# A change to a kernel

A Trainium2 kernel in Tile for eight cores. Each change is traced through the code before it is run; then its result is given, and at the end why.

## The inputs

From the reference program:

~~~python
kernel_name = 'mk_pixart_seq_d1_seqx_r4_846424'
~~~

The reference program's inputs, by name, type and shape, before any split over the cores:

~~~text
x: bfloat16 [32, 256, 256]
cond_1024: bfloat16 [32, 256]
ctx_1024: bfloat16 [32, 256, 256]
L0_xcond_W_mod: bfloat16 [256, 1536]
L0_xcond_b_mod: bfloat16 [1536]
L0_xcond_W_qkv: bfloat16 [256, 768]
L0_xcond_b_qkv: bfloat16 [768]
L0_xcond_W_proj: bfloat16 [256, 256]
L0_xcond_b_proj: bfloat16 [256]
L0_xcond_W_qc: bfloat16 [256, 256]
L0_xcond_b_qc: bfloat16 [256]
L0_xcond_W_kvc: bfloat16 [256, 512]
L0_xcond_b_kvc: bfloat16 [512]
L0_xcond_W_cproj: bfloat16 [256, 256]
L0_xcond_b_cproj: bfloat16 [256]
L0_xcond_W_mlp1: bfloat16 [256, 1024]
L0_xcond_b_mlp1: bfloat16 [1024]
L0_xcond_W_mlp2: bfloat16 [1024, 256]
L0_xcond_b_mlp2: bfloat16 [256]
~~~

## The kernel

This version passes the check below.

~~~python
import numpy as np
from concourse import bass, mybir
from concourse.kernels.custom_comms.mesh import tile_mesh_allgather_device
BF = mybir.dt.bfloat16
F32 = mybir.dt.float32
ACT = mybir.ActivationFunctionType
ALU = mybir.AluOpType
ET = mybir.EngineType
LN_EPS = 1e-6
NB = 4
EXP_SET = "natural_log_exp_and_others"
GELU_SET = "gelu_apprx_tanh_and_others"
P = "L0_xcond_"
def input_shard_spec():
    s = ("core_a", "core_b", "hbm")
    return {"x": (s, None, None), "ctx_1024": (s, None, None), "cond_1024": (s, None)}
class Kern:
    def __init__(self, tc, ins, outs):
        self.tc, self.nc, self.ins, self.out = tc, tc.nc, ins, outs[0]
    def w(self, name):
        return self.ins[P + name]
    def load_w(self, eng, name, cols=None):
        src = self.w(name)
        K, N = src.shape
        k = K // 128
        t = self.const.tile([128, k, N], BF, name="sb_" + name)
        eng.dma_start(out=t[:], in_=src.rearrange("(k p) n -> p k n", p=128))
        return t
    def setup(self):
        nc, tc, ins = self.nc, self.tc, self.ins
        c = self.const
        nc.scalar.preload_act_table_set(EXP_SET)
        self.ident = c.tile([128, 128], BF, name="ident")
        nc.gpsimd.memset(self.ident[:], 1.0)
        nc.gpsimd.affine_select(out=self.ident[:], in_=self.ident[:], pattern=[[-1, 128]], compare_op=ALU.is_equal, fill=0.0,
                                base=0, channel_multiplier=1)
        self.warm = c.tile([128, 512], BF, name="warm")
        nc.vector.memset(self.warm[:], 0.0)
        self.mhalf = c.tile([128, 2], F32, name="mhalf")
        nc.vector.memset(self.mhalf[:], -0.5)
        self.epsc = c.tile([128, 1], F32, name="epsc")
        nc.vector.memset(self.epsc[:], LN_EPS)
        self.ones = c.tile([1, 256], BF, name="ones")
        nc.vector.memset(self.ones[:], 1.0)
        mk = c.tile([128, 4, 2, 16], BF, name="mk_src")
        nc.vector.memset(mk[:], 0.0)
        nc.vector.memset(mk[:, :, 0, :], 1.0)
        self.mk = mk
        x, ctx, wmod = ins["x"], ins["ctx_1024"], self.w("W_mod")
        x0 = c.tile([128, 1, 2, 256], BF, name="x0")
        xr = c.tile([128, NB - 1, 2, 256], BF, name="xr")
        c0 = c.tile([128, 1, 2, 256], BF, name="c0")
        cr = c.tile([128, NB - 1, 2, 256], BF, name="cr")
        self.x = [x0[:, 0]] + [xr[:, b] for b in range(NB - 1)]
        self.ctx = [c0[:, 0]] + [cr[:, b] for b in range(NB - 1)]
        def tok(src, lo, hi):
            return src[lo:hi].rearrange("b (t p) h -> p b t h", p=128)
        nc.sync.dma_start(out=x0[:], in_=tok(x, 0, 1))
        self.cond = c.tile([2 * NB, 128], BF, name="cond")
        nc.scalar.dma_start(out=self.cond[:], in_=ins["cond_1024"].rearrange("b (k c) -> (b k) c", c=128))
        self.Wmod = c.tile([128, 2, 1536], BF, name="Wmod")
        nc.sync.dma_start(out=self.Wmod[:, :, 0:512], in_=wmod[:, 0:512].rearrange("(k p) n -> p k n", p=128))
        self.rowsA = c.tile([16, 128], BF, name="rowsA")
        nc.scalar.dma_start(out=self.rowsA[0:12, :], in_=self.w("b_mod").rearrange("(r c) -> r c", c=128))
        nc.scalar.dma_start(out=self.rowsA[12:14, :], in_=self.w("b_qkv")[0:256].rearrange("(r c) -> r c", c=128))
        nc.sync.dma_start(out=self.rowsA[14:16, :], in_=self.w("b_qc").rearrange("(r c) -> r c", c=128))
        self.Wqkv = self.load_w(nc.sync, "W_qkv")
        self.brow = {}
        def row(eng, n, lo, hi):
            t = c.tile([1, hi - lo], BF, name=f"row_{n}{lo}")
            eng.dma_start(out=t[:], in_=self.w(n)[lo:hi].unsqueeze(0))
            self.brow[n, lo] = t
        nc.sync.dma_start(out=xr[:], in_=tok(x, 1, NB))
        nc.sync.dma_start(out=self.Wmod[:, :, 512:1536], in_=wmod[:, 512:1536].rearrange("(k p) n -> p k n", p=128))
        self.rowsB = c.tile([12, 128], BF, name="rowsB")
        row(nc.sync, "b_mod", 512, 768)
        row(nc.sync, "b_mod", 1280, 1536)
        row(nc.sync, "b_proj", 0, 256)
        nc.sync.dma_start(out=self.rowsB[0:2, :], in_=self.w("b_qkv")[512:768].rearrange("(r c) -> r c", c=128))
        nc.sync.dma_start(out=self.rowsB[2:4, :], in_=self.w("b_kvc")[256:512].rearrange("(r c) -> r c", c=128))
        nc.sync.dma_start(out=self.rowsB[4:12, :], in_=self.w("b_mlp1").rearrange("(r c) -> r c", c=128))
        self.Wproj = self.load_w(nc.sync, "W_proj")
        self.Wqc = self.load_w(nc.sync, "W_qc")
        nc.sync.dma_start(out=c0[:], in_=tok(ctx, 0, 1))
        self.Wkvc = self.load_w(nc.sync, "W_kvc")
        self.Wcproj = self.load_w(nc.sync, "W_cproj")
        row(nc.sync, "b_cproj", 0, 256)
        self.b2 = c.tile([NB, 256], BF, name="b2")
        nc.sync.dma_start(out=self.b2[:], in_=self.w("b_mlp2")[:].partition_broadcast(NB))
        nc.sync.dma_start(out=cr[:], in_=tok(ctx, 1, NB))
        self.W1 = self.load_w(nc.sync, "W_mlp1")
        self.W2 = self.load_w(nc.sync, "W_mlp2")
        self.vx = {}
        for b in range(NB):
            for a in ("s", "c"):
                t = c.tile([128, 2, 16, 17], BF, name=f"vx{a}{b}")
                nc.gpsimd.memset(t[:, :, :, 16:17], 1.0)
                self.vx[a, b] = t
        self.R = c.tile([128, 2 * NB, 2, 2, 8], F32, name="Rall")
    def masks(self):
        nc, c = self.nc, self.const
        prod = c.tile([128, 128], F32, name="mk_prod")
        nc.vector.tensor_tensor(out=prod[:], in0=self.ident[:], in1=self.mk[:].rearrange("p a b c -> p (a b c)"), op=ALU.mult)
        self.mask = c.tile([128, 2], F32, name="mask")
        nc.vector.reduce_sum(out=self.mask[:, 0:1], in_=prod[:], axis=mybir.AxisListType.X)
        nc.vector.tensor_scalar(out=self.mask[:, 1:2], in0=self.mask[:, 0:1], scalar1=-1.0, scalar2=1.0, op0=ALU.mult, op1=ALU.add)
    def warm_up(self, n):
        ps = self.ps.tile([128, 256], F32, name="pw", tag="ot")
        for _ in range(n):
            self.nc.tensor.matmul(ps[:], lhsT=self.warm[:, 0:128], rhs=self.warm[:, 0:256], start=True, stop=True)
    def silu(self):
        nc, c = self.nc, self.const
        ps = self.ps.tile([128, 2, 256], BF, name="psl", tag="ot")
        cT = ps[:, 0, 0:2 * NB]
        nc.tensor.transpose(cT, self.cond[:], self.ident[0:2 * NB, 0:2 * NB])
        nc.tensor.transpose(ps[:, 0, 16:32], self.rowsA[:], self.ident[0:16, 0:16])
        e = c.tile([128, 2 * NB], F32, name="sl_e")
        nc.scalar.activation(out=e[:], in_=cT, func=ACT.Exp, scale=-1.0)
        nc.vector.tensor_scalar(out=e[:], in0=e[:], scalar1=1.0, scalar2=None, op0=ALU.add)
        nc.vector.reciprocal(out=e[:], in_=e[:])
        self.scT = c.tile([128, NB, 2], BF, name="scT")
        nc.vector.tensor_tensor(out=self.scT[:].rearrange("p b k -> p (b k)"), in0=cT, in1=e[:], op=ALU.mult)
        self.bA = c.tile([128, 16], F32, name="bA")
        nc.vector.tensor_copy(out=self.bA[:], in_=ps[:, 0, 16:32])
    def bias_T(self):
        nc, c = self.nc, self.const
        ps = self.ps.tile([128, 2, 256], BF, name="pbT", tag="ot")
        nc.tensor.transpose(ps[:, 0, 0:12], self.rowsB[:], self.ident[0:12, 0:12])
        self.b1 = c.tile([128, 8], F32, name="b1")
        self.bv = c.tile([128, 4], BF, name="bv")
        nc.vector.tensor_copy(out=self.bv[:], in_=ps[:, 0, 0:4])
        nc.vector.tensor_copy(out=self.b1[:], in_=ps[:, 0, 4:12])
    def mod_cols(self, which):
        nc, c = self.nc, self.const
        base = 0 if which == 0 else 768
        ps = self.ps.tile([128, 256], F32, name="pmod", tag="ot")
        for i in range(4):
            for k in range(2):
                nc.tensor.matmul(ps[:, i * NB:(i + 1) * NB], lhsT=self.Wmod[:, k, base + i * 128: base + (i + 1) * 128],
                                 rhs=self.scT[:, :, k], start=k == 0, stop=k == 1)
        t = c.tile([128, 4, NB], F32, name=f"mod{which}")
        o = base // 128
        nc.vector.tensor_tensor(out=t[:], in0=ps[:, 0:4 * NB].rearrange("p (i b) -> p i b", b=NB),
                                in1=self.bA[:, o:o + 4].unsqueeze(2).to_broadcast([128, 4, NB]), op=ALU.add)
        nc.vector.tensor_scalar(out=t[:, 2:4, :], in0=t[:, 2:4, :], scalar1=1.0, scalar2=None, op0=ALU.add)
        self.mod[which] = t
    def rows_to_all(self, src, n, name):
        d = self.tc.dram_tile([n, src.shape[-1]], BF, name="d_" + name)
        self.nc.sync.dma_start(out=d[:], in_=src)
        return d
    def all_row(self, d, r, name):
        t = self.const.tile([128, d.shape[-1]], BF, name=name)
        self.nc.sync.dma_start(out=t[:], in_=d[r].partition_broadcast(128))
        return t
    def row_mm(self, name, n, terms, bias):
        ps = self.ps.tile([n, 256], F32, name=name, tag="ot")
        for i, (l, r) in enumerate(terms):
            self.nc.tensor.matmul(ps[:], lhsT=l, rhs=r, start=i == 0, stop=False)
        self.nc.tensor.matmul(ps[:], lhsT=self.ones[:, 0:n], rhs=bias, start=False, stop=True)
        return ps
    def gate_rows(self):
        nc, c = self.nc, self.const
        self.rows0 = c.tile([NB, 2, 256], BF, name="rows0")
        self.g0f = c.tile([NB, 256], F32, name="g0f")
        ps = self.row_mm("pg", NB, [(self.scT[:, :, k], self.Wmod[:, k, 512:768]) for k in range(2)], self.brow["b_mod", 512][:])
        nc.vector.tensor_copy(out=self.g0f[:], in_=ps[:])
        nc.gpsimd.tensor_copy(out=self.rows0[:, 0, :], in_=self.g0f[:])
    def gate_rows2(self):
        nc, rows = self.nc, self.rows0
        ps = self.row_mm("pbe", NB, [(self.bv[:, k:k + 1].to_broadcast([128, NB]), self.Wproj[:, k, :]) for k in range(2)],
                         self.brow["b_proj", 0][:])
        nc.vector.tensor_tensor(out=rows[:, 1, :], in0=ps[:], in1=self.g0f[:], op=ALU.mult)
        d = self.rows_to_all(rows[:].rearrange("n a c -> n (a c)"), NB, "rows0")
        self.grow = [self.all_row(d, b, f"grow{b}") for b in range(NB)]
    def gate_apply(self, b):
        nc = self.nc
        g = self.grow[b]
        wg = self.wk.tile([128, 2, 256], BF, name="Wpg", tag="Wpg", bufs=2)
        nc.gpsimd.tensor_tensor(out=wg[:], in0=self.Wproj[:], in1=g[:, 0:256].unsqueeze(1).to_broadcast([128, 2, 256]), op=ALU.mult)
        xb = self.wk.tile([128, 2, 256], F32, name="xb", tag="xb", bufs=2)
        nc.gpsimd.tensor_tensor(out=xb[:], in0=self.x[b], in1=g[:, 256:512].unsqueeze(1).to_broadcast([128, 2, 256]), op=ALU.add)
        self.Wpg[b], self.xb[b] = wg, xb
    def cross_rows(self):
        nc, c = self.nc, self.const
        ps = self.row_mm("pbe", 1, [(self.bv[:, 2 + k:3 + k], self.Wcproj[:, k, :]) for k in range(2)], self.brow["b_cproj", 0][:])
        r = c.tile([1, 256], BF, name="rowc")
        nc.vector.tensor_copy(out=r[:], in_=ps[:])
        self.beffc = self.all_row(self.rows_to_all(r[:], 1, "rowc"), 0, "beffc")
    def mlp_rows(self):
        nc, c = self.nc, self.const
        ps = self.row_mm("pg", NB, [(self.scT[:, :, k], self.Wmod[:, k, 1280:1536]) for k in range(2)], self.brow["b_mod", 1280][:])
        rows = c.tile([NB, 2, 256], BF, name="rows1")
        nc.vector.tensor_copy(out=rows[:, 0, :], in_=ps[:])
        nc.gpsimd.tensor_tensor(out=rows[:, 1, :], in0=self.b2[:], in1=rows[:, 0, :], op=ALU.mult)
        d = self.rows_to_all(rows[:].rearrange("n a c -> n (a c)"), NB, "rows1")
        self.mrow = [self.all_row(d, b, f"mrow{b}") for b in range(NB)]
    def ln_stats(self, src, key, ts=(0, 1)):
        nc, wk = self.nc, self.wk
        if 0 in ts:
            self.lnst[key] = tuple(wk.tile([128, 2, n], F32, name="ln", tag=f"ln{n}", bufs=6) for n in (6, 2, 1))
        st, mv, nm = self.lnst[key]
        for t in ts:
            nc.vector.bn_stats(out=st[:, t, :], in_=src[:, t, :])
        for t in ts:
            nc.vector.bn_aggr(out=mv[:, t, :], in_=st[:, t, :])
        if 1 in ts:
            nc.vector.tensor_scalar(out=nm[:, :, 0], in0=mv[:, :, 0], scalar1=-1.0, scalar2=None, op0=ALU.mult)
    def ln_apply(self, src, key, eng=None, rs_eng=None):
        nc, wk = self.nc, self.wk
        _, mv, nm = self.lnst[key]
        rs = wk.tile([128, 2], F32, name="rs", tag="rs", bufs=6)
        if rs_eng is nc.scalar:
            nc.scalar.activation(out=rs[:], in_=mv[:, :, 1], func=ACT.Ln, bias=self.epsc[:])
            nc.scalar.activation(out=rs[:], in_=rs[:], func=ACT.Exp, scale=-0.5)
        else:
            nc.gpsimd.tensor_scalar(out=rs[:], in0=mv[:, :, 1], scalar1=LN_EPS, scalar2=None, op0=ALU.add)
            nc.gpsimd.tensor_tensor(out=rs[:], in0=rs[:], in1=self.mhalf[:], op=ALU.pow)
        xn = wk.tile([128, 2, 256], BF, name="xn", tag="xn", bufs=6)
        eng = eng or nc.gpsimd
        for t in range(2):
            eng.tensor_scalar(out=xn[:, t, :], in0=src[:, t, :], scalar1=nm[:, t, :], scalar2=rs[:, t:t + 1],
                              op0=ALU.add, op1=ALU.mult)
        self.xn[key] = xn
    def transpose_to(self, key, src, name, mod=None, b=None, bufs=3):
        nc = self.nc
        ps = self.ps.tile([128, 2, 256], BF, name="pT", tag="ot")
        for f in range(2):
            for t in range(2):
                nc.tensor.transpose(ps[:, f, t * 128:(t + 1) * 128], src[:, t, f * 128:(f + 1) * 128], self.ident[:])
        o = self.wk.tile([128, 2, 256], BF, name=name, tag=name, bufs=bufs)
        if mod is None:
            nc.vector.tensor_copy(out=o[:], in_=ps[:])
        else:
            m = self.mod[mod]
            for f in range(2):
                nc.vector.tensor_scalar(out=o[:, f, :], in0=ps[:, f, :], scalar1=m[:, 2 + f, b:b + 1], scalar2=m[:, f, b:b + 1],
                                        op0=ALU.mult, op1=ALU.add)
        self.T[key] = o
    def q_proj(self, key, src, W, col0, bcol):
        nc = self.nc
        q = self.q[key] = self.wk.tile([128, 2, 256], BF, name="qT", tag="qT", bufs=3)
        ps = self.ps.tile([128, 2, 256], F32, name="pq", tag="ot")
        for m in range(2):
            for k in range(2):
                nc.tensor.matmul(ps[:, m, :], lhsT=W[:, k, col0 + m * 128:col0 + (m + 1) * 128], rhs=src[:, k, :], start=k == 0, stop=k == 1)
        for m in range(2):
            b = self.bA[:, bcol + m:bcol + m + 1]
            if key == ("s", 0):
                nc.scalar.activation(out=q[:, m, :], in_=ps[:, m, :], func=ACT.Identity, bias=b)
            else:
                nc.vector.tensor_scalar(out=q[:, m, :], in0=ps[:, m, :], scalar1=b, scalar2=None, op0=ALU.add)
    def k_proj(self, key, src, W, col0):
        nc = self.nc
        a = key[0]
        kz = self.kz[key] = self.wk.tile([128, 2, 512], BF, name="kz", tag="kz" + a, bufs=2 if a == "s" else 4)
        ps = self.ps.tile([128, 512], F32, name="pk", tag="ot")
        for m in range(2):
            for k in range(2):
                nc.tensor.matmul(ps[:, m * 256:(m + 1) * 256], lhsT=W[:, k, col0 + m * 128:col0 + (m + 1) * 128], rhs=src[:, k, :],
                                 start=k == 0, stop=k == 1)
        src, eng = ps, nc.vector
        if a == "c":
            src, eng = self.wk.tile([128, 512], BF, name="kraw", tag="kraw", bufs=2), nc.gpsimd
            nc.vector.tensor_copy(out=src[:], in_=ps[:])
        for par in range(2):
            eng.tensor_scalar(out=kz[:, par, :], in0=src[:], scalar1=self.mask[:, par:par + 1], scalar2=None, op0=ALU.mult)
    def v_proj(self, key, src, W, col0):
        nc = self.nc
        ps = self.ps.tile([128, 2, 256], F32, name="pv", tag="ot")
        for t in range(2):
            for k in range(2):
                nc.tensor.matmul(ps[:, t, :], lhsT=src[:, k, t * 128:(t + 1) * 128], rhs=W[:, k, col0:col0 + 256], start=k == 0, stop=k == 1)
        nc.vector.tensor_copy(out=self.vx[key][:, :, :, 0:16], in_=ps[:].rearrange("p t (h d) -> p t h d", d=16))
    def head_id(self, i):
        f, r = divmod(i, 8)
        par, j = divmod(r, 4)
        return f, par, j
    def scores(self, key, i0, widths):
        nc = self.nc
        q, kz = self.q[key], self.kz[key]
        tiles, where, i = [], {}, i0
        for w in widths:
            ps = self.psc.tile([128, w, 512], F32, name="sc", tag="sc")
            tiles.append((ps, i, w))
            for n in range(w):
                where[i] = ps[:, n]
                i += 1
        for kb in range(2):
            for i in where:
                f, par, j = self.head_id(i)
                nc.tensor.matmul(where[i][:, kb * 256:(kb + 1) * 256],
                                 lhsT=kz[32 * j:32 * j + 32, par, f * 256 + kb * 128:f * 256 + kb * 128 + 128],
                                 rhs=q[32 * j:32 * j + 32, f, :], start=True, stop=True)
        for ps, i, w in tiles:
            pt = self.wk.tile([128, w, 512], BF, name="pt", tag="pt", bufs=12)
            nc.scalar.activation(out=pt[:], in_=ps[:], func=ACT.Exp, scale=0.25)
            for n in range(w):
                self.pt[key, i + n] = pt[:, n]
    def av(self, key, f):
        nc = self.nc
        a, b = key
        o = self.ps.tile([128, 2, 8, 17], F32, name="po", tag="ot")
        for i in range(8 * f, 8 * f + 8):
            _, par, j = self.head_id(i)
            hl = 2 * j + par
            pt = self.pt.pop((key, i))
            for t in range(2):
                for kb in range(2):
                    nc.tensor.matmul(o[:, t, hl, :], lhsT=pt[:, kb * 256 + t * 128:kb * 256 + t * 128 + 128],
                                     rhs=self.vx[key][:, kb, f * 8 + hl, :], start=kb == 0, stop=kb == 1)
        r = self.R[:, (0 if a == "s" else NB) + b, f]
        nc.vector.reciprocal(out=r, in_=o[:, :, :, 16])
        if f == 0:
            self.at[key] = self.wk.tile([128, 2, 256], BF, name="at", tag="at", bufs=3)
        nc.vector.tensor_tensor(out=self.at[key][:, :, f * 128:(f + 1) * 128].rearrange("p t (h d) -> p t h d", d=16),
                                in0=o[:, :, :, 0:16], in1=r.unsqueeze(3).to_broadcast([128, 2, 8, 16]), op=ALU.mult)
    def proj(self, key, nm):
        nc = self.nc
        a, b = key
        W = self.Wpg[b] if a == "s" else self.Wcproj
        src = self.T["at" + a, b]
        ps = self.ps.tile([128, 2, 256], F32, name="pp", tag="ot")
        for t in range(2):
            for k in range(2):
                nc.tensor.matmul(ps[:, t, :], lhsT=src[:, k, t * 128:(t + 1) * 128], rhs=W[:, k, :], start=k == 0, stop=k == 1)
        o = self.wk.tile([128, 2, 256], F32, name=nm, tag=nm, bufs=3 if a == "s" else 2)
        (self.x1 if a == "s" else self.x2)[b] = o
        nc.vector.tensor_tensor(out=o[:], in0=ps[:], in1=(self.xb if a == "s" else self.x1p)[b][:], op=ALU.add)
        self.ln_stats(o, (nm, b))
        self.ln_apply(o, (nm, b), nc.vector if key == ("c", NB - 1) else None)
    def resid(self, key, nm):
        a, b = key
        o = (self.x1 if a == "s" else self.x2)[b]
        p = self.wk.tile([128, 2, 256], F32, name=nm + "p", tag=nm + "p", bufs=4)
        add = self.beffc[:] if a == "s" else self.mrow[b][:, 256:512]
        self.nc.gpsimd.tensor_tensor(out=p[:], in0=o[:], in1=add.unsqueeze(1).to_broadcast([128, 2, 256]), op=ALU.add)
        (self.x1p if a == "s" else self.x2p)[b] = p
    def mlp1(self, bs, g):
        nc = self.nc
        n = len(bs)
        w = 4 // n
        if g == 0:
            for b in bs:
                self.h[b] = self.wk.tile([128, 8, 256], BF, name="hT", tag="hT", bufs=3)
        ps = self.psc.tile([128, 2, 512], F32, name="ph", tag="sc")
        pv = ps[:].rearrange("p a b -> p (a b)").rearrange("p (m i c) -> p m i c", m=w, i=n)
        for mi in range(w):
            m = g * w + mi
            for i, b in enumerate(bs):
                for k in range(2):
                    nc.tensor.matmul(pv[:, mi, i, :], lhsT=self.W1[:, k, m * 128:(m + 1) * 128], rhs=self.T["x2", b][:, k, :],
                                     start=k == 0, stop=k == 1)
                nc.scalar.activation(out=self.h[b][:, m, :], in_=pv[:, mi, i, :], func=ACT.Gelu_apprx_tanh, bias=self.b1[:, m:m + 1])
    def mlp2(self, b, t):
        nc = self.nc
        pv = self.ps.tile([128, 256], F32, name="py", tag="ot")
        for k in range(8):
            nc.tensor.matmul(pv[:], lhsT=self.h[b][:, k, t * 128:(t + 1) * 128], rhs=self.W2[:, k, :], start=k == 0, stop=k == 7)
        y = self.wk.tile([128, 256], F32, name="y0", tag="y0", bufs=4)
        nc.vector.tensor_tensor(out=y[:], in0=pv[:], in1=self.mrow[b][:, 0:256], op=ALU.mult)
        nc.vector.tensor_tensor(out=self.y[:, b, t, :], in0=y[:], in1=self.x2p[b][:, t, :], op=ALU.add)
    def run(self):
        tc, nc = self.tc, self.nc
        for n in "mod Wpg xb lnst xn T q kz pt at x1 x1p x2 x2p h".split():
            setattr(self, n, {})
        self.y = self.const.tile([128, NB, 2, 256], BF, name="yout")
        tasks = []
        def T(name, stages, deps, emit, prio, bank="ot"):
            tasks.append(dict(name=name, stages=stages, deps=deps, emit=emit, prio=prio, bank=bank))
        C = 0.512
        order = [("s", 0), ("s", 1), ("s", 2), ("c", 0), ("s", 3), ("c", 1), ("c", 2), ("c", 3)]
        start = {k: i * 16 for i, k in enumerate(order)}
        load = dict(cond=2600, x0=2300, xr=5800, wmod=3500, wqkv=4700, wmodr=7500, rowsB=8800, wproj=8000, wqc=9800, c0=10200,
                    wkvc=10900, wcproj=11400, cr=12600, w1=14200, w2=15700)
        T("mask", [("DVE", 600)], [], self.masks, -40, None)
        T("warm", [("PE", 2900)], [], lambda: self.warm_up(14), -39)
        T("silu", [("PE", 100), ("ACT", 100), ("DVE", 500)], ["cond"], self.silu, -30)
        T("bT", [("PE", 100), ("DVE", 200)], ["rowsB", "HEAD4"], self.bias_T, 0)
        T("mod0", [("PE", 200), ("DVE", 250)], ["silu", "wmod"], lambda: self.mod_cols(0), -28)
        LN, AP = 960, 1900
        gates = {1: "xT0", 2: "HEAD8", 3: "HEAD32"}
        for b in range(NB):
            pr = start["s", b] - 20
            def lnx(b=b):
                self.ln_stats(self.x[b], ("x", b))
                self.ln_apply(self.x[b], ("x", b), *((nc.vector, nc.scalar) if b == 0 else ()))
            T(f"lnx{b}", [("DVE", LN), ("ACT", 290), ("DVE", 520)] if b == 0 else [("DVE", LN), ("POOL", AP)],
              ["x0"] if b == 0 else ["xr", gates[b]], lnx, pr - (12 if b == 0 else 6), None)
            T(f"xT{b}", [("PE", 512 * C), ("DVE", 640)], [f"lnx{b}", "mod0"], lambda b=b: self.transpose_to(("x", b), self.xn["x", b], "xT", 0, b), pr)
            T(f"ks{b}", [("PE", 1024 * C), ("DVE", 1316)], [f"xT{b}", "wqkv"], lambda b=b: self.k_proj(("s", b), self.T["x", b], self.Wqkv, 256), pr)
            T(f"qs{b}", [("PE", 1024 * C), ("ACT", 540) if b == 0 else ("DVE", 784)], [f"xT{b}", "wqkv"],
              lambda b=b: self.q_proj(("s", b), self.T["x", b], self.Wqkv, 0, 12), pr)
            T(f"vs{b}", [("PE", 1024 * C), ("DVE", 600)], [f"xT{b}", "wqkv"], lambda b=b: self.v_proj(("s", b), self.T["x", b], self.Wqkv, 512), pr + 8)
        T("grow0", [("PE", 768 * C), ("DVE", 330)], ["wmodr", "silu", "HEAD4"], self.gate_rows, 1)
        T("grows", [("PE", 768 * C), ("DVE", 340), ("SP", 5000)], ["bT", "wproj", "grow0", "HEAD4"], self.gate_rows2, 1)
        T("crow", [("PE", 768 * C), ("DVE", 330), ("SP", 5000)], ["bT", "wcproj", "HEAD12"], self.cross_rows, 5)
        T("mrow", [("PE", 768 * C), ("DVE", 330), ("SP", 7000)], ["wmodr", "silu", "HEAD36"], self.mlp_rows, 31)
        T("mod1", [("PE", 200), ("DVE", 250)], ["silu", "wmodr", "HEAD40"], lambda: self.mod_cols(1), 50)
        for b in range(NB):
            T(f"g0{b}", [("POOL", 2200)], ["grows", f"HEAD{start['s', b] + 8}"], lambda b=b: self.gate_apply(b), start["s", b] + 2, None)
            pr = start["c", b] - 14
            def lnc(b=b):
                self.ln_stats(self.ctx[b], ("k", b))
                self.ln_apply(self.ctx[b], ("k", b))
            T(f"lnc{b}", [("DVE", LN), ("POOL", AP)], ["c0" if b == 0 else "cr", f"HEAD{max(start['c', b] - 32, 0)}"], lnc, pr - 6, None)
            T(f"cT{b}", [("PE", 512 * C), ("DVE", 600)], [f"lnc{b}"], lambda b=b: self.transpose_to(("k", b), self.xn["k", b], "cT"), pr)
            T(f"kc{b}", [("PE", 1024 * C), ("DVE", 600), ("POOL", 2100)], [f"cT{b}", "wkvc"], lambda b=b: self.k_proj(("c", b), self.T["k", b], self.Wkvc, 0), pr)
            T(f"vc{b}", [("PE", 1024 * C), ("DVE", 600)], [f"cT{b}", "wkvc"], lambda b=b: self.v_proj(("c", b), self.T["k", b], self.Wkvc, 256), pr + 4)
        for a in "sc":
            for b in range(NB):
                last = (a, b) == ("c", NB - 1)
                pr = start[a, b] + (6 if a == "s" else 10)
                if last:
                    pr = 60
                for f in range(2):
                    T(f"av{a}{b}{f}", [("PE", 840), ("DVE", 500)], [f"E{a}{b}{f * 8 + 7}", f"v{a}{b}"], lambda a=a, b=b, f=f: self.av((a, b), f), pr)
                T(f"aT{a}{b}", [("PE", 512 * C), ("DVE", 600)], [f"av{a}{b}0", f"av{a}{b}1"],
                  lambda a=a, b=b: self.transpose_to(("at" + a, b), self.at[a, b], "aT"), pr)
                nm = "x1" if a == "s" else "x2"
                deps = [f"aT{a}{b}"] + ([f"g0{b}"] if a == "s" else [f"x1p{b}", "wcproj"])
                T(f"{nm}p{b}", [("POOL", 1250)], [f"pj{a}{b}", "crow" if a == "s" else "mrow"], lambda a=a, b=b, nm=nm: self.resid((a, b), nm), pr + 5, None)
                T(f"pj{a}{b}", [("PE", 1024 * C), ("DVE", 610), ("DVE", 890)] + ([("POOL", 850), ("DVE", 640)] if last else [("POOL", AP)]),
                  deps, lambda a=a, b=b, nm=nm: self.proj((a, b), nm), pr)
                md = None if a == "s" else 1
                T(f"{nm}T{b}", [("PE", 512 * C), ("DVE", 620)], [f"pj{a}{b}"] + ([] if a == "s" else ["mod1"]),
                  lambda b=b, nm=nm, md=md: self.transpose_to((nm, b), self.xn[nm, b], nm + "T", md, b), pr)
                if a == "s":
                    T(f"qc{b}", [("PE", 1024 * C), ("DVE", 784)], [f"x1T{b}", "wqc"], lambda b=b: self.q_proj(("c", b), self.T["x1", b], self.Wqc, 0, 14), pr)
        groups = [((0, 1), 112), ((2,), 128), ((3,), 128)]
        gate_at = {}
        for bs, at in groups:
            ng = 4 if len(bs) == 2 else 2
            for g in range(ng):
                T(f"m1{bs[0]}_{g}", [("PE", 2048 * C), ("ACT", 4 * 270)], [f"x2T{b}" for b in bs] + [f"HEAD{at}", "w1", "bT"],
                  lambda bs=bs, g=g: self.mlp1(bs, g), 105 + bs[0], "sc")
            for b in bs:
                for t in range(2):
                    T(f"m2{b}{t}", [("PE", 2048 * C), ("DVE", 670)], [f"m1{bs[0]}_{ng - 1}", f"x2p{b}", "w2"], lambda b=b, t=t: self.mlp2(b, t), 108 + b)
            gate_at.setdefault(at, []).append([f"m1{bs[0]}_{g}" for g in range(ng)])
        with tc.manual_schedule(engines={ET.PE, ET.Activation, ET.DVE, ET.Pool}):
            self.setup()
            self.simulate(tasks, order, gate_at, load)
    def simulate(self, tasks, order, gate_at, load):
        nc = self.nc
        heads = [(k, i) for k in order for i in range(16)]
        NH, LAT = len(heads), 170
        fin = dict(load)
        fin["HEAD0"] = 0
        eng = dict(PE=0.0, DVE=700.0, POOL=1800.0, ACT=1400.0, SP=0.0)
        n = 0
        ring = {"ot": [0.0] * 2, "sc": [0.0] * 3}
        pend = sorted(tasks, key=lambda d: d["prio"])
        gelu_mode = False
        self.log = log = []
        def ready(d):
            r = 0.0
            for nm in d["deps"]:
                if nm not in fin:
                    return None
                r = max(r, fin[nm] + LAT)
            if d["bank"]:
                rg = sorted(ring[d["bank"][:2]])
                r = max(r, rg[0] + LAT)
            return r
        while n < NH or pend:
            t = eng["PE"]
            for m in range(n + 1):
                fin.setdefault(f"HEAD{m}", t)
            tr = None
            if n < NH and not (n in gate_at and any(nm not in fin for g in gate_at[n] for nm in g)):
                (a, b), i = heads[n]
                if f"q{a}{b}" in fin and f"k{a}{b}" in fin:
                    tr = max(fin[f"q{a}{b}"], fin[f"k{a}{b}"], sorted(ring["sc"])[1]) + LAT
            if tr is not None and tr <= t + 50:
                if gelu_mode:
                    nc.scalar.preload_act_table_set(EXP_SET)
                    gelu_mode = False
                    eng["ACT"] += 1300
                self.scores((a, b), i, (2, 2))
                t = eng["PE"] = max(t, tr) + 108 + 270 + 108
                log.append((round(t), f"S{a}{b}:{i}"))
                for w in (2, 2):
                    eng["ACT"] = max(eng["ACT"], t + LAT) + 52 + 426 * w
                    r = ring["sc"]
                    r[r.index(min(r))] = eng["ACT"]
                    for _ in range(w):
                        fin[f"E{a}{b}{i}"] = eng["ACT"]
                        i += 1
                        n += 1
                continue
            best, cand = None, []
            for d in pend:
                r = ready(d)
                if r is None:
                    continue
                e0 = d["stages"][0][0] if d["stages"] else None
                if e0 is None or r <= (t if e0 == "PE" else max(t, eng[e0])) + 30:
                    best = d
                    break
                cand.append(r)
            if best is None:
                nxt = [r for r in cand if r > t] + ([tr] if tr is not None else [])
                assert nxt, ("stuck", t, n, [d["name"] for d in pend])
                gap = min(nxt) - t
                if gap > 300 and min(ring["ot"]) <= t and t > 2000:
                    self.warm_up(int(gap // 200))
                eng["PE"] = min(nxt)
                continue
            d = best
            pend.remove(d)
            if not d["stages"]:
                fin[d["name"]] = max(fin[x] for x in d["deps"])
                continue
            if d["name"].startswith("m1") and not gelu_mode:
                nc.scalar.preload_act_table_set(GELU_SET)
                gelu_mode = True
                eng["ACT"] = max(eng["ACT"], t) + 1300
            e = ready(d) - LAT
            d["emit"]()
            hold = None
            for g, c in d["stages"]:
                if g == "ACT" and d["name"].startswith("m1"):
                    e = eng[g] = max(e + LAT, eng[g] + c)
                else:
                    e += LAT
                    e = eng[g] = max(e, eng[g]) + c
                if g != "PE" and hold is None:
                    hold = e
            if d["bank"]:
                r = ring[d["bank"][:2]]
                r[r.index(min(r))] = e if hold is None else hold
            fin[d["name"]] = e
            log.append((round(t), d["name"]))
        self.est = dict(eng)
def kernel(tc, ins, outs):
    nc = tc.nc
    K = Kern(tc, ins, outs)
    with tc.sbuf_pool(name="const", bufs=1) as const, tc.sbuf_pool(name="wk", bufs=2) as wk:
        K.const, K.wk = const, wk
        with tc.psum_pool(name="psc", bufs=3) as psc, tc.psum_pool(name="ps", bufs=2) as ps:
            K.psc, K.ps = psc, ps
            K.run()
        every = const.tile([128, 8, NB * 512], BF, name="every")
        tile_mesh_allgather_device(tc, every[:], K.y[:].rearrange("p b t h -> p (b t h)"), "R p f -> S p R f",
                                   replica_groups=[list(range(8))])
        ov = outs[0].rearrange("(r b) (t p) h -> p r b t h", r=8, p=128)
        for r in range(8):
            nc.sync.dma_start(out=ov[:, r], in_=every[:, r, :].rearrange("p (b t h) -> p b t h", b=NB, t=2))
~~~

## The check

Each version is built for the chip and then run in the instruction-level simulator with its race detector on. The run must end, and the outputs must be finite and agree with the reference within bounds. A version can fail by a data race, a semaphore race, a deadlock, NaN or inf, wrong values, a read of memory that it has not written, or a refusal by the build. The simulator fills memory that was never written with NaN and refuses most reads of bytes that still belong to an earlier tile. Tile gives a tile its slot at its first write; tiles of one tag take their slots in the order in which the code first writes them, while other ready work may be reordered; a deadlock over slots is found when the kernel is built.

## Change 1, to the kernel above

~~~diff
--- before.py
+++ after.py
@@ -14,6 +14,15 @@
 def input_shard_spec():
     s = ("core_a", "core_b", "hbm")
     return {"x": (s, None, None), "ctx_1024": (s, None, None), "cond_1024": (s, None)}
+class Feat:
+    def __init__(self, tile, dma):
+        self.tile, self.dma = tile, dma
+    def all(self, k):
+        return self.tile[:, :, k, :] if self.dma else self.tile[:, k, :]
+    def tok(self, k, t):
+        return self.tile[:, t, k, :] if self.dma else self.tile[:, k, t * 128:(t + 1) * 128]
+    def like(self, ap):
+        return ap.rearrange("p (t c) -> p t c", t=2) if self.dma else ap
 class Kern:
     def __init__(self, tc, ins, outs):
         self.tc, self.nc, self.ins, self.out = tc, tc.nc, ins, outs[0]
@@ -221,28 +230,40 @@
             eng.tensor_scalar(out=xn[:, t, :], in0=src[:, t, :], scalar1=nm[:, t, :], scalar2=rs[:, t:t + 1],
                               op0=ALU.add, op1=ALU.mult)
         self.xn[key] = xn
-    def transpose_to(self, key, src, name, mod=None, b=None, bufs=3):
-        nc = self.nc
-        ps = self.ps.tile([128, 2, 256], BF, name="pT", tag="ot")
-        for f in range(2):
-            for t in range(2):
-                nc.tensor.transpose(ps[:, f, t * 128:(t + 1) * 128], src[:, t, f * 128:(f + 1) * 128], self.ident[:])
-        o = self.wk.tile([128, 2, 256], BF, name=name, tag=name, bufs=bufs)
-        if mod is None:
-            nc.vector.tensor_copy(out=o[:], in_=ps[:])
+    def transpose_to(self, key, src, name, mod=None, b=None, bufs=2, dma=False):
+        nc = self.nc
+        if dma:
+            o = self.wk.tile([128, 2, 2, 128], BF, name=name, tag=name, bufs=bufs)
+            nc.sync.dma_start_transpose(out=o[:].rearrange("p t f c -> p (t f) c"), in_=src[:].rearrange("p t h -> p (t h)"))
+            ft = Feat(o, True)
+            src_of = ft.all
+            if mod is not None:
+                o = self.wk.tile([128, 2, 2, 128], BF, name=name + "m", tag=name + "m", bufs=bufs)
+                ft = Feat(o, True)
         else:
+            ps = self.ps.tile([128, 2, 256], BF, name="pT", tag="ot")
+            for f in range(2):
+                for t in range(2):
+                    nc.tensor.transpose(ps[:, f, t * 128:(t + 1) * 128], src[:, t, f * 128:(f + 1) * 128], self.ident[:])
+            o = self.wk.tile([128, 2, 256], BF, name=name + "e", tag=name + "e", bufs=1)
+            ft = Feat(o, False)
+            src_of = lambda f: ps[:, f, :]
+            if mod is None:
+                nc.vector.tensor_copy(out=o[:], in_=ps[:])
+        if mod is not None:
             m = self.mod[mod]
             for f in range(2):
-                nc.vector.tensor_scalar(out=o[:, f, :], in0=ps[:, f, :], scalar1=m[:, 2 + f, b:b + 1], scalar2=m[:, f, b:b + 1],
+                nc.vector.tensor_scalar(out=ft.all(f), in0=src_of(f), scalar1=m[:, 2 + f, b:b + 1], scalar2=m[:, f, b:b + 1],
                                         op0=ALU.mult, op1=ALU.add)
-        self.T[key] = o
+        self.T[key] = ft
     def q_proj(self, key, src, W, col0, bcol):
         nc = self.nc
         q = self.q[key] = self.wk.tile([128, 2, 256], BF, name="qT", tag="qT", bufs=3)
         ps = self.ps.tile([128, 2, 256], F32, name="pq", tag="ot")
         for m in range(2):
             for k in range(2):
-                nc.tensor.matmul(ps[:, m, :], lhsT=W[:, k, col0 + m * 128:col0 + (m + 1) * 128], rhs=src[:, k, :], start=k == 0, stop=k == 1)
+                nc.tensor.matmul(src.like(ps[:, m, :]), lhsT=W[:, k, col0 + m * 128:col0 + (m + 1) * 128], rhs=src.all(k),
+                                 start=k == 0, stop=k == 1)
         for m in range(2):
             b = self.bA[:, bcol + m:bcol + m + 1]
             if key == ("s", 0):
@@ -252,11 +273,11 @@
     def k_proj(self, key, src, W, col0):
         nc = self.nc
         a = key[0]
-        kz = self.kz[key] = self.wk.tile([128, 2, 512], BF, name="kz", tag="kz" + a, bufs=2 if a == "s" else 4)
+        kz = self.kz[key] = self.wk.tile([128, 2, 512], BF, name="kz", tag="kz" + a, bufs=3 if a == "s" else 4)
         ps = self.ps.tile([128, 512], F32, name="pk", tag="ot")
         for m in range(2):
             for k in range(2):
-                nc.tensor.matmul(ps[:, m * 256:(m + 1) * 256], lhsT=W[:, k, col0 + m * 128:col0 + (m + 1) * 128], rhs=src[:, k, :],
+                nc.tensor.matmul(src.like(ps[:, m * 256:(m + 1) * 256]), lhsT=W[:, k, col0 + m * 128:col0 + (m + 1) * 128], rhs=src.all(k),
                                  start=k == 0, stop=k == 1)
         src, eng = ps, nc.vector
         if a == "c":
@@ -269,7 +290,7 @@
         ps = self.ps.tile([128, 2, 256], F32, name="pv", tag="ot")
         for t in range(2):
             for k in range(2):
-                nc.tensor.matmul(ps[:, t, :], lhsT=src[:, k, t * 128:(t + 1) * 128], rhs=W[:, k, col0:col0 + 256], start=k == 0, stop=k == 1)
+                nc.tensor.matmul(ps[:, t, :], lhsT=src.tok(k, t), rhs=W[:, k, col0:col0 + 256], start=k == 0, stop=k == 1)
         nc.vector.tensor_copy(out=self.vx[key][:, :, :, 0:16], in_=ps[:].rearrange("p t (h d) -> p t h d", d=16))
     def head_id(self, i):
         f, r = divmod(i, 8)
@@ -292,7 +313,7 @@
                                  lhsT=kz[32 * j:32 * j + 32, par, f * 256 + kb * 128:f * 256 + kb * 128 + 128],
                                  rhs=q[32 * j:32 * j + 32, f, :], start=True, stop=True)
         for ps, i, w in tiles:
-            pt = self.wk.tile([128, w, 512], BF, name="pt", tag="pt", bufs=12)
+            pt = self.wk.tile([128, w, 512], BF, name="pt", tag="pt", bufs=10)
             nc.scalar.activation(out=pt[:], in_=ps[:], func=ACT.Exp, scale=0.25)
             for n in range(w):
                 self.pt[key, i + n] = pt[:, n]
@@ -322,7 +343,7 @@
         ps = self.ps.tile([128, 2, 256], F32, name="pp", tag="ot")
         for t in range(2):
             for k in range(2):
-                nc.tensor.matmul(ps[:, t, :], lhsT=src[:, k, t * 128:(t + 1) * 128], rhs=W[:, k, :], start=k == 0, stop=k == 1)
+                nc.tensor.matmul(ps[:, t, :], lhsT=src.tok(k, t), rhs=W[:, k, :], start=k == 0, stop=k == 1)
         o = self.wk.tile([128, 2, 256], F32, name=nm, tag=nm, bufs=3 if a == "s" else 2)
         (self.x1 if a == "s" else self.x2)[b] = o
         nc.vector.tensor_tensor(out=o[:], in0=ps[:], in1=(self.xb if a == "s" else self.x1p)[b][:], op=ALU.add)
@@ -331,7 +352,7 @@
     def resid(self, key, nm):
         a, b = key
         o = (self.x1 if a == "s" else self.x2)[b]
-        p = self.wk.tile([128, 2, 256], F32, name=nm + "p", tag=nm + "p", bufs=4)
+        p = self.wk.tile([128, 2, 256], F32, name=nm + "p", tag=nm + "p", bufs=3 if a == "s" else 4)
         add = self.beffc[:] if a == "s" else self.mrow[b][:, 256:512]
         self.nc.gpsimd.tensor_tensor(out=p[:], in0=o[:], in1=add.unsqueeze(1).to_broadcast([128, 2, 256]), op=ALU.add)
         (self.x1p if a == "s" else self.x2p)[b] = p
@@ -348,7 +369,8 @@
             m = g * w + mi
             for i, b in enumerate(bs):
                 for k in range(2):
-                    nc.tensor.matmul(pv[:, mi, i, :], lhsT=self.W1[:, k, m * 128:(m + 1) * 128], rhs=self.T["x2", b][:, k, :],
+                    x2 = self.T["x2", b]
+                    nc.tensor.matmul(x2.like(pv[:, mi, i, :]), lhsT=self.W1[:, k, m * 128:(m + 1) * 128], rhs=x2.all(k),
                                      start=k == 0, stop=k == 1)
                 nc.scalar.activation(out=self.h[b][:, m, :], in_=pv[:, mi, i, :], func=ACT.Gelu_apprx_tanh, bias=self.b1[:, m:m + 1])
     def mlp2(self, b, t):
@@ -367,6 +389,11 @@
         tasks = []
         def T(name, stages, deps, emit, prio, bank="ot"):
             tasks.append(dict(name=name, stages=stages, deps=deps, emit=emit, prio=prio, bank=bank))
+        def trans(name, evac, deps, fn, prio, dma):
+            if dma:
+                T(name, [("SP", 1300), (None, 1600)] + ([("DVE", 530)] if evac > 400 else []), deps, lambda: fn(True), prio, None)
+            else:
+                T(name, [("PE", 512 * C), ("DVE", evac)], deps, lambda: fn(False), prio)
         C = 0.512
         order = [("s", 0), ("s", 1), ("s", 2), ("c", 0), ("s", 3), ("c", 1), ("c", 2), ("c", 3)]
         start = {k: i * 16 for i, k in enumerate(order)}
@@ -386,7 +413,7 @@
                 self.ln_apply(self.x[b], ("x", b), *((nc.vector, nc.scalar) if b == 0 else ()))
             T(f"lnx{b}", [("DVE", LN), ("ACT", 290), ("DVE", 520)] if b == 0 else [("DVE", LN), ("POOL", AP)],
               ["x0"] if b == 0 else ["xr", gates[b]], lnx, pr - (12 if b == 0 else 6), None)
-            T(f"xT{b}", [("PE", 512 * C), ("DVE", 640)], [f"lnx{b}", "mod0"], lambda b=b: self.transpose_to(("x", b), self.xn["x", b], "xT", 0, b), pr)
+            trans(f"xT{b}", 640, [f"lnx{b}", "mod0"], lambda dma, b=b: self.transpose_to(("x", b), self.xn["x", b], "xT", 0, b, dma=dma), pr, b > 0)
             T(f"ks{b}", [("PE", 1024 * C), ("DVE", 1316)], [f"xT{b}", "wqkv"], lambda b=b: self.k_proj(("s", b), self.T["x", b], self.Wqkv, 256), pr)
             T(f"qs{b}", [("PE", 1024 * C), ("ACT", 540) if b == 0 else ("DVE", 784)], [f"xT{b}", "wqkv"],
               lambda b=b: self.q_proj(("s", b), self.T["x", b], self.Wqkv, 0, 12), pr)
@@ -403,7 +430,7 @@
                 self.ln_stats(self.ctx[b], ("k", b))
                 self.ln_apply(self.ctx[b], ("k", b))
             T(f"lnc{b}", [("DVE", LN), ("POOL", AP)], ["c0" if b == 0 else "cr", f"HEAD{max(start['c', b] - 32, 0)}"], lnc, pr - 6, None)
-            T(f"cT{b}", [("PE", 512 * C), ("DVE", 600)], [f"lnc{b}"], lambda b=b: self.transpose_to(("k", b), self.xn["k", b], "cT"), pr)
+            trans(f"cT{b}", 331, [f"lnc{b}"], lambda dma, b=b: self.transpose_to(("k", b), self.xn["k", b], "cT", dma=dma), pr, True)
             T(f"kc{b}", [("PE", 1024 * C), ("DVE", 600), ("POOL", 2100)], [f"cT{b}", "wkvc"], lambda b=b: self.k_proj(("c", b), self.T["k", b], self.Wkvc, 0), pr)
             T(f"vc{b}", [("PE", 1024 * C), ("DVE", 600)], [f"cT{b}", "wkvc"], lambda b=b: self.v_proj(("c", b), self.T["k", b], self.Wkvc, 256), pr + 4)
         for a in "sc":
@@ -414,16 +441,17 @@
                     pr = 60
                 for f in range(2):
                     T(f"av{a}{b}{f}", [("PE", 840), ("DVE", 500)], [f"E{a}{b}{f * 8 + 7}", f"v{a}{b}"], lambda a=a, b=b, f=f: self.av((a, b), f), pr)
-                T(f"aT{a}{b}", [("PE", 512 * C), ("DVE", 600)], [f"av{a}{b}0", f"av{a}{b}1"],
-                  lambda a=a, b=b: self.transpose_to(("at" + a, b), self.at[a, b], "aT"), pr)
+                trans(f"aT{a}{b}", 331, [f"av{a}{b}0", f"av{a}{b}1"],
+                      lambda dma, a=a, b=b: self.transpose_to(("at" + a, b), self.at[a, b], "aT", dma=dma), pr, not last)
                 nm = "x1" if a == "s" else "x2"
                 deps = [f"aT{a}{b}"] + ([f"g0{b}"] if a == "s" else [f"x1p{b}", "wcproj"])
-                T(f"{nm}p{b}", [("POOL", 1250)], [f"pj{a}{b}", "crow" if a == "s" else "mrow"], lambda a=a, b=b, nm=nm: self.resid((a, b), nm), pr + 5, None)
+                T(f"{nm}p{b}", [("POOL", 1250)], [f"pj{a}{b}", "crow" if a == "s" else "mrow"] + (["pjc0"] if (a, b) == ("s", 3) else []), lambda a=a, b=b, nm=nm: self.resid((a, b), nm), pr + 5, None)
                 T(f"pj{a}{b}", [("PE", 1024 * C), ("DVE", 610), ("DVE", 890)] + ([("POOL", 850), ("DVE", 640)] if last else [("POOL", AP)]),
                   deps, lambda a=a, b=b, nm=nm: self.proj((a, b), nm), pr)
                 md = None if a == "s" else 1
-                T(f"{nm}T{b}", [("PE", 512 * C), ("DVE", 620)], [f"pj{a}{b}"] + ([] if a == "s" else ["mod1"]),
-                  lambda b=b, nm=nm, md=md: self.transpose_to((nm, b), self.xn[nm, b], nm + "T", md, b), pr)
+                trans(f"{nm}T{b}", 331 if a == "s" else 640, [f"pj{a}{b}"] + ([] if a == "s" else ["mod1"]),
+                      lambda dma, a=a, b=b, nm=nm, md=md: self.transpose_to((nm, b), self.xn[nm, b], nm + "T", md, b, 2 if a == "s" else 3, dma), pr,
+                      not last)
                 if a == "s":
                     T(f"qc{b}", [("PE", 1024 * C), ("DVE", 784)], [f"x1T{b}", "wqc"], lambda b=b: self.q_proj(("c", b), self.T["x1", b], self.Wqc, 0, 14), pr)
         groups = [((0, 1), 112), ((2,), 128), ((3,), 128)]
@@ -493,8 +521,8 @@
                 r = ready(d)
                 if r is None:
                     continue
-                e0 = d["stages"][0][0] if d["stages"] else None
-                if e0 is None or r <= (t if e0 == "PE" else max(t, eng[e0])) + 30:
+                e0 = d["stages"][0][0]
+                if r <= (t if e0 == "PE" else max(t, eng[e0])) + 30:
                     best = d
                     break
                 cand.append(r)
@@ -508,9 +536,6 @@
                 continue
             d = best
             pend.remove(d)
-            if not d["stages"]:
-                fin[d["name"]] = max(fin[x] for x in d["deps"])
-                continue
             if d["name"].startswith("m1") and not gelu_mode:
                 nc.scalar.preload_act_table_set(GELU_SET)
                 gelu_mode = True
@@ -521,10 +546,12 @@
             for g, c in d["stages"]:
                 if g == "ACT" and d["name"].startswith("m1"):
                     e = eng[g] = max(e + LAT, eng[g] + c)
+                elif g is None:
+                    e += c
                 else:
                     e += LAT
                     e = eng[g] = max(e, eng[g]) + c
-                if g != "PE" and hold is None:
+                if g not in ("PE", None) and hold is None:
                     hold = e
             if d["bank"]:
                 r = ring[d["bank"][:2]]
~~~

### Trace

1. Hunks in order.
- `Feat`: two layouts. DMA: [128, t, f, 128]; PE: [128, f, 256].
- `transpose_to`: a `nc.sync.dma_start_transpose` path with tags `name` and `name+"m"`; the PE path takes tag `name+"e"`, bufs=1.
- `q_proj`, `k_proj`, `v_proj`, `proj`, `mlp1`: operands go through `all`, `tok`, `like`.
- Bufs: `kzs` 2→3, `pt` 12→10, `x1p` 4→3.
- `trans` builds tasks with SP and `None` stages; DMA is used for xT1-3, cT0-3, aT except c3, x1T0-3, x2T0-2.
- `x1p3` gains dependency `pjc0`.
- `simulate`: the empty-stage branches go; a `None` stage adds time without an engine.

2. Layout of the DMA result. The source is viewed as [128 tokens, 512], column t*256 + f*128 + p. The output view `"p t f c -> p (t f) c"` has block index j = 2t+f. A blockwise 128×128 transpose gives out[p, j, c] = in[c, 128j+p], so o[p,t,f,c] = src[c, t, 128f+p]. Is that what the readers assume? `all(k)` is `tile[:, :, k, :]`, feature block k over tokens (t, c); `tok(k,t)` is `tile[:, t, k, :]`. Both match the old `src[:, k, t*128+c]`. First block t=0,f=0 is j=0; middle t=0,f=1 is j=1; last t=1,f=1 is j=3. The indices agree.

3. Matmul shapes. For DMA tiles rhs is [128,2,128], step 256 elements between t blocks. `src.like(ps[:, m, :])` turns 256 contiguous floats into [128,2,128]. Output is 256 fp32, 1024 bytes, inside one 2 KiB bank. In `mlp1` group (0,1), `pv[:, mi, i, :]` is 256 wide and both tiles are DMA ones. For b=3 the tile is `Feat(o, False)` and `like` returns the slice. `lhsT=src.tok(k,t)` is 128 contiguous columns in either case. Every former plain index of `self.T` has been converted: q, k, v, proj, mlp1.

4. Legality of the DMA transpose. The Trainium skill's DMA page asks for HWDGE issue, SBUF destination, 2-byte dtype, a partition dimension in multiples of 16, and 32-byte alignment. Here: SP, SBUF tile, BF, 128 partitions, 1024-byte slots. Sources `xn` and `at` are BF tiles of [128,2,256] in SBUF, so no PSUM operand reaches a DMA.

5. Could two transposing streams corrupt each other? The same page names that hazard for different streams. All transposes are on `nc.sync`; the scalar queue carries only ordinary loads. One stream exists. The allgather is a possible remote-write neighbour: its input `K.y` needs every mlp2, hence every local transpose, before this core sends. Arrival from a faster peer depends on lines inside `tile_mesh_allgather_device` that are not printed; Tile does serialize transposes against remote sends.

6. First writers of new tiles. DMA path with `mod`: the DMA writes `o`; `src_of = ft.all` is bound to the first `ft`, since a bound method keeps its object. Then `o` and `ft` are replaced by the "m" tile, and `nc.vector.tensor_scalar(out=ft.all(f), in0=src_of(f)` runs for f=0,1, filling both halves. Without `mod`, `T[key]` is the DMA tile. In the PE path `src_of` reads `ps`, and the lambda is used before `ps` changes. No read precedes a write.

7. Space. Old transposed tags: five of 3×1024 = 15360 bytes. New: xT 2+xTm 2+xTe 1 = 5; cT 2; aT 2+aTe 1 = 3; x1T 2; x2T 3+x2Tm 3+x2Te 1 = 7; total 19 KiB = 19456. Growth 4096. `kzs` adds 2048. `pt` falls by 2×2048 = 4096, `x1p` by 2048. Net is 0 bytes, so the passing footprint is kept.

8. Scheduler bookkeeping. `eng` has "SP". A DMA task's e0 is "SP"; `None` only comes second, where `e += c`. Bank is None, so `hold` does not matter. `fn` is a parameter of each `trans` call, so `lambda: fn(True)` binds correctly. No task has empty stages, so the removed branches were dead.

9. Slots of `x1p`, 3 bufs for four writers. Does x1p3's Pool write stall on x1p0, whose reader is the DVE add in pjc0? The added `["pjc0"]` makes pjc0's emission come first, which closes a Pool cycle.

10. Slots of `pt`: each score group writes 2 tiles, so 10 slots hold 20 heads. Group 6 (heads 20-23) needs the first tile freed by `avs00`. Is that av emitted ahead of it? E7 ends with group 2. The `sc` ring of three lets group 3 go when the first exp of group 2 ends, and each later group about 1808 ns after. From E7 to group 6 is roughly 4.5 µs, of which scores take 2×486 on PE. Work ahead of prio 6 includes xT1/ks1/qs1 at -4, `bT` at 0, vs1 at 4, the row tasks at 1 to 5; ks1 and qs1 must precede group 5 in any case. There is room for an 840 ns av, though `ot` banks held by DVE could narrow it. For a later pair the same count holds: f=0 of the pair must be consumed before head 20 past its start.

11. DMA tags with 2 bufs. cT2 needs kc0 and vc0 done; vc0 has prio 38, kc2 82, and lnc2 is gated by HEAD64. xTm for b=3 needs vs1 (prio 4), while lnx3 waits HEAD32. aT third use needs the first pj, and pj tasks keep aT's order, as s0, s1, s2. x1T2 needs qc0, which has the same priority as x1T0 and is emitted earlier. The SP engine is outside `manual_schedule`'s engine set, so a transpose whose slot is not free need not stand ahead of ready SP work.

12. `qT` keeps 3 bufs while the order of qc and qs may move with the longer DMA latency. qc1 on DVE could wait for s2's last scores, whose exps need `pt` slots and so avs evacuated by DVE. Whether the emission reaches that ring cannot be completed by hand; `kzs` at 3 loosens the neighbouring ring, and the DVE carries fewer evacuations.

13. Weighing. Values, layout, space and operand rules close. The riskiest new access is the 10-slot `pt` ring together with `qT`; the priority order of `av` before later heads is what closes it, by estimate rather than proof. A pass is forecast, with deadlock at build as the main alternative.

Verdict before the run: it passes the check (chance of passing: 75 in 100).

### Result

The version passed the check.

## Why change 1 passed

A near version deadlocked:

~~~text
concourse.bass_interp.DeadlockException: Deadlock detected!
Tile x1p_1121 (needed by I-1122, InstTensorTensor from kernel.py::357) is waiting for a slot of tag 'x1p' (without tag= or offset=, a tile's tag is its name) of pool 'wk' (bufs=2); all of that tag's slots are held by x1p_1034, x1p_699.
If the tiles on a line above must be live at the same time, raise bufs= for their tag or give some of them another tag.
Core 0, ins I-1131, InstTensorScalarPtr from kernel.py::287 deadlocked waiting for instruction I-1122, InstTensorTensor from kernel.py::357 to start in instruction I-1131
[cut]
~~~

From that version to this one:

~~~diff
--- before.py
+++ after.py
@@ -274,5 +274,5 @@
         nc = self.nc
         a = key[0]
-        kz = self.kz[key] = self.wk.tile([128, 2, 512], BF, name="kz", tag="kz" + a, bufs=2 if a == "s" else 4)
+        kz = self.kz[key] = self.wk.tile([128, 2, 512], BF, name="kz", tag="kz" + a, bufs=3 if a == "s" else 4)
         ps = self.ps.tile([128, 512], F32, name="pk", tag="ot")
         for m in range(2):
@@ -314,5 +314,5 @@
                                  rhs=q[32 * j:32 * j + 32, f, :], start=True, stop=True)
         for ps, i, w in tiles:
-            pt = self.wk.tile([128, w, 512], BF, name="pt", tag="pt", bufs=12)
+            pt = self.wk.tile([128, w, 512], BF, name="pt", tag="pt", bufs=10)
             nc.scalar.activation(out=pt[:], in_=ps[:], func=ACT.Exp, scale=0.25)
             for n in range(w):
@@ -353,5 +353,5 @@
         a, b = key
         o = (self.x1 if a == "s" else self.x2)[b]
-        p = self.wk.tile([128, 2, 256], F32, name=nm + "p", tag=nm + "p", bufs=2 if a == "s" else 4)
+        p = self.wk.tile([128, 2, 256], F32, name=nm + "p", tag=nm + "p", bufs=3 if a == "s" else 4)
         add = self.beffc[:] if a == "s" else self.mrow[b][:, 256:512]
         self.nc.gpsimd.tensor_tensor(out=p[:], in0=o[:], in1=add.unsqueeze(1).to_broadcast([128, 2, 256]), op=ALU.add)
@@ -446,5 +446,5 @@
                 nm = "x1" if a == "s" else "x2"
                 deps = [f"aT{a}{b}"] + ([f"g0{b}"] if a == "s" else [f"x1p{b}", "wcproj"])
-                T(f"{nm}p{b}", [("POOL", 1250)], [f"pj{a}{b}", "crow" if a == "s" else "mrow"], lambda a=a, b=b, nm=nm: self.resid((a, b), nm), pr + 5, None)
+                T(f"{nm}p{b}", [("POOL", 1250)], [f"pj{a}{b}", "crow" if a == "s" else "mrow"] + (["pjc0"] if (a, b) == ("s", 3) else []), lambda a=a, b=b, nm=nm: self.resid((a, b), nm), pr + 5, None)
                 T(f"pj{a}{b}", [("PE", 1024 * C), ("DVE", 610), ("DVE", 890)] + ([("POOL", 850), ("DVE", 640)] if last else [("POOL", AP)]),
                   deps, lambda a=a, b=b, nm=nm: self.proj((a, b), nm), pr)
~~~

The tightest place is the Pool queue around tag `x1p`. A slot comes free only when `proj` for the matching cross block has read `self.x1p[b]`. The near version had two slots: the message shows both held while a third `x1p` tile, needed by I-1122, an InstTensorTensor of Pool's add in `resid`, waits. I-1131, an InstTensorScalarPtr at line 287, is queued behind it. Counted from the diff's hunk at line 274, that line is the key-mask multiply in `k_proj`, which runs on Pool for a cross block. So cross work that `resid` does not need stands behind the blocked add in Pool's manual order; the rest of the cycle, back to the `proj` that would free a slot, is not in the printed part of the message.

This version has `bufs=3 if a == "s" else 4`, so x1p0, x1p1 and x1p2 never wait for a slot. The fourth, x1p3, needs x1p0's slot, and `(["pjc0"] if (a, b) == ("s", 3) else [])` has the reader of x1p0 emitted first, so the Pool add stands behind all that its slot release needs. The space for the third slot, and for the third `kzs` slot, comes from `pt` going 12→10: 4096 bytes freed against 2048 plus 2048 between the two versions. Tile's rule, from the message: a tile waits while all slots of its tag are held.

The trace in hindsight. The forecast was right. Step 9 decided it: four writers, three slots, and the `pjc0` dependency; the near run confirms that ring as the danger. Step 7's "Net is 0 bytes" recounts correctly: +4096, +2048, −4096, −2048.

Step 11 is unproved, though not shown false, at "x1T2 needs qc0, which has the same priority as x1T0 and is emitted earlier": `start` is 0 for s0, so both have priority 6 and precede x1T2 at 38 only by priority; the `qc0` dependency also includes `wqc`, and readiness can pass over it, so emission order is likely, not fixed.

Step 13 is false at "the priority order of `av` before later heads is what closes it": `simulate` emits a ready score group before it looks at any task, so `prio` orders tasks only among themselves, and an `av` goes first only while the next heads are not ready. Steps 10 and 12 rested on timing estimates; the pass settles both the `pt` and `qT` doubts for the build. Step 5 left unprinted allgather lines open; a simulator pass is no proof for transposes beside remote writes on a chip.

To carry over. When a manually ordered engine writes a tag with fewer slots than writers, check that each reused slot's last reader, and that reader's own work on the same engine, is emitted before the write that reuses it.
